# A change to a kernel

A Trainium2 kernel in raw Bass. Each change is traced through the code before it is run; then its result is given, and at the end why.

## The inputs

From the reference program:

~~~python
kernel_name = 'mk_adj_preln_d2_adj_r2_905e27'
~~~

The reference program's inputs, by name, type and shape:

~~~text
x: float32 [3327, 256]
adj: float32 [3327, 3327]
L0_gnn_W: float32 [256, 256]
L0_gnn_b: float32 [256]
L1_gnn_W1: float32 [256, 64]
L1_gnn_W2: float32 [64, 64]
L1_gnn_W3: float32 [256, 64]
L1_gnn_U1: float32 [2, 256, 256]
L1_gnn_U2: float32 [2, 256, 256]
L1_gnn_U3: float32 [2, 256, 256]
L1_gnn_gamma: float32 [256]
L1_gnn_beta: float32 [256]
~~~

## The kernel

This version passes the check below. Parts that the changes do not touch are left out, as marked.

~~~python
import concourse.bass as bass
from concourse.bass import OrderedEngineSet
from concourse import mybir
from contextlib import ExitStack
FP32 = mybir.dt.float32
BF16 = mybir.dt.bfloat16
FP16 = mybir.dt.float16
I32 = mybir.dt.int32
ALU = mybir.AluOpType
ACT = mybir.ActivationFunctionType
AX = mybir.AxisListType
P = 128
N = 3327
D = 256
DA = 64
DC = D // P
NT = (N + P - 1) // P
NP = NT * P
# ... lines 19 to 21 left out
DMA = 16
# ... lines 23 to 50 left out
FLIP_AT = (12, 14, 18, 21)
HALF_T = NT // 2
HALF_N = HALF_T * P
CHUNK = 512
# ... lines 55 to 62 left out
TEAMS = [(k, min(TEAM, NT - k)) for k in range(0, NT, TEAM)]
NTEAM = len(TEAMS)
TEAM_STARTS = [t0 for t0, _ in TEAMS]
FLIP_P = 4
P_GROUPS = [(k, min(FLIP_P, NT - k)) for k in range(0, NT, FLIP_P)]
NG = len(P_GROUPS)
def graph_layers(nc, x, adj, w0, b0, w1, w2, w3, u1, u2, u3, gamma, beta, out):
    ctx = ExitStack()
    with ctx:
        def sb(name, shape, dt=FP32):
            return ctx.enter_context(nc.sbuf_tensor(name, shape, dt))
        def sem(name):
            return ctx.enter_context(nc.semaphore(name))
        s_dram = nc.dram_tensor("s_scratch", [NT, P, NP], BF16, kind="Internal").ap()
        x1_dram = nc.dram_tensor("x1_scratch", [P, NT * D], FP32, kind="Internal").ap()
        xa_dram = nc.dram_tensor("xa_scratch", [NT, P, D], FP32, kind="Internal").ap()
# ... lines 79 to 88 stand in the diff
        expo = [expo_all[:, b, :] for b in range(2)]
        natural = [expo[b][:, 0:NP // 2].bitcast(BF16) for b in range(2)]
        window = sb("window", [P, NP + 8])
        scraps = sb("scraps", [P, NP], mybir.dt.uint8)
        terms = scraps[:, 0:N]
        flags_row = scraps[0:1, 0:4 * P].bitcast(FP32)
        probs_t = sb("probs_t", [P, NP])
        q_stage = sb("q_stage", [P, P])
        ident_bf = q_stage[:, 0:P // 2].bitcast(BF16)
        zeros_bf = q_stage[:, P // 2:P].bitcast(BF16)
        s_tile = [sb(f"s_tile{b}", [P, NT, P], BF16) for b in range(2)]
# ... lines 100 to 106 left out
        unused = turned[:, :].bitcast(mybir.dt.uint8)[:, 0:N]
        y_tile = sb("y_tile", [P, D])
        y_in = y_tile
        turned_team = [window[:, b * TEAM * D:(b + 1) * TEAM * D] for b in range(2)]
        q_team = [window[:, (2 * D + b * P) * TEAM:(2 * D + (b + 1) * P) * TEAM] for b in range(2)]
        w1_raw = ht[0][:, 0:DC * DA].rearrange("p (c a) -> p c a", c=DC)
        w2_raw = ht[1][0:DA, 0:DA]
        w1_turned = xfb[0:DA, 0:D]
        s_buf = [s_tile[0], s_tile[1]] + [home[:, c0:c0 + NP // 2].bitcast(BF16).rearrange("p (k q) -> p k q", k=NT)
                                          for home, c0 in ((probs_t, (DC + 1) * D), (window, 0))]
        w0_sb = probs_t[:, 0:DC * D].rearrange("p (c n) -> p c n", c=DC)
# ... lines 118 to 123 stand in the diff
        x1_homes = [(home.rearrange("p (t d) -> p t d", t=n), n) for home, n in (
            (expo[0][:, 0:13 * D], 13), (k_all[:, 1, 0:6 * D], 6), (k_all[:, 0, 2 * D:6 * D], 4), (late_home[:, 0:3 * D], 3))]
        x1_tiles = [home[:, i, :] for home, n in x1_homes for i in range(n)]
        ident = sb("ident", [P, P])
        ones_bf = sb("ones_bf", [P, 1], BF16)
        stats = sb("stats", [P, NT, 6])
        mean = sb("mean", [P, NT])
        var = sb("var", [P, NT])
        rstd = sb("rstd", [P, NT])
        row_n = sb("row_n", [P, NT])
        col_n = sb("col_n", [P, NT])
# ... lines 135 to 215 left out
        bank = [ctx.enter_context(nc.psum_tensor(f"bank{i}", [P, 512], FP32)) for i in range(4)]
        lg = [ctx.enter_context(nc.psum_tensor(f"lg{i}", [P, 2 * CHUNK], FP32)) for i in range(2)]
        flip_ps = bank[0:2]
        pv_ps = bank[2]
        s_ps = bank[3]
        conv_ps = [s_ps, lg[1]]
        x_in = [sem(f"x_in_{g}") for g in range(NTEAM)]
# ... lines 223 to 226 left out
        x1_stored = sem("x1_stored")
        xa_in = sem("xa_in")
        x1_in = sem("x1_in")
        out_done = sem("out_done")
        x_pad = sem("x_pad")
        consts_ready = sem("consts_ready")
        var_ready = sem("var_ready")
        std_ready = sem("std_ready")
        moments_x = sem("moments_x")
        deviations_x = sem("deviations_x")
        norm_x = sem("norm_x")
# ... lines 238 to 244 stand in the diff
        high_second = sem("high_second")
        low_second = sem("low_second")
        y_norm = sem("y_norm")
        y_moments = sem("y_moments")
        y_centred = sem("y_centred")
        gamma_in = sem("gamma_in")
        conv_done = sem("conv_done")
        conv_turned = sem("conv_turned")
        conv_turned_out = sem("conv_turned_out")
        proj_done = sem("proj_done")
        s_made = sem("s_made")
# ... lines 256 to 262 left out
        keys_out = sem("keys_out")
        team_stored = [sem(f"team_stored_{b}") for b in range(2)]
        queries_out = sem("queries_out")
        nat_in = [sem(f"nat_in_{n}") for n in range(2)]
# ... lines 267 to 283 left out
        s_in = [[sem(f"s_in_{n}_{b}") for b in range(2)] for n in range(2)]
        q_in = [[sem(f"q_in_{n}_{b}") for b in range(2)] for n in range(2)]
        xa_stored = [[sem(f"xa_stored_{n}_{b}") for b in range(2)] for n in range(2)]
# ... lines 287 to 290 left out
        fb_ready = [sem(f"fb_ready_{n}") for n in range(2)]
        fb_turned = [sem(f"fb_turned_{n}") for n in range(2)]
        lead_ready = sem("lead_ready")
        x_added = sem("x_added")
        lo_ready = [sem(f"lo_ready_{n}") for n in range(2)]
        logits_used = [sem(f"logits_used_{n}") for n in range(2)]
        p_flipped = [sem(f"p_flipped_{n}") for n in range(2)]
        xa_ready = [sem(f"xa_ready_{n}") for n in range(2)]
        y_out = [sem(f"y_out_{n}") for n in range(2)]
        y_done = [sem(f"y_done_{n}") for n in range(2)]
        qk_out = sem("qk_out")
# ... lines 302 to 307 stand in the diff
            (proj_out, 1),
            *[(xa_stored[n][b], DMA) for n in range(2) for b in range(2)],
            *[(y_stored[n], DMA) for n in range(2)],
            (q_stored[1], DMA),
            *[(s_done[n], 2) for n in range(2)],
            *[(fb_ready[n], 1) for n in range(2)],
            *[(fb_turned[n], 1) for n in range(2)],
            *[(lo_ready[n], 1) for n in range(2)],
            *[(logits_used[n], 2) for n in range(2)],
            *[(p_flipped[n], 1) for n in range(2)],
            *[(xa_ready[n], 2) for n in range(2)],
# ... lines 319 to 322 left out
        V, A, G, T = nc.vector, nc.scalar, nc.gpsimd, nc.tensor
# ... lines 324 to 331 left out
        def by_half(t0, n):
            pieces = []
            for h in range(2):
                k0, k1 = max(t0, HALF_T * h), min(t0 + n, HALF_T * (h + 1))
                if k0 < k1:
                    pieces.append((h, k0, k1))
            return pieces
        def stores_of(g):
            return sum(len(by_half(*TEAMS[f])) for f in range(g % 2, g, 2))
        def at(i, j):
            return i * 4 + j, i * 2 + j // 2, j % 2, i + j // 4, j % 4
        def convolve_all(eng, convolve):
            convolve(at(0, 0), at(0, 1), first=True)
            with eng.Fori(0, NT // 4) as i:
                for j in range(1, 5):
                    convolve(at(i, j), at(i, j + 1))
# ... lines 348 to 351 left out
        def tile4(buf, t, part):
            if isinstance(t, int):
                return buf[:, t, part, :]
            return buf[:, bass.ds(t, 1), part:part + 1, :].rearrange("p a q d -> p (a q d)")
        def dram_tile(buf, t):
            return buf[t] if isinstance(t, int) else buf[bass.ds(t, 1)].rearrange("a p n -> (a p) n")
        def flat(ap):
            return ap.rearrange("p a b -> p (a b)")
        block = ctx.enter_context(nc.Block())
        @block.sync
        def _(sp):
            def spread(v):
                return v.rearrange("(a n) -> a n", a=1).broadcast_to([P, D])
            for g, (t0, n) in enumerate(TEAMS):
                full = min(n, NT - 1 - t0)
                sp.dma_start(xcur[:, t0:t0 + full, :], x[t0 * P:(t0 + full) * P, :].rearrange("(t p) d -> p t d", p=P)).then_inc(
                    x_in[g], DMA)
            sp.wait_ge(x_pad, 1)
            sp.dma_start(xcur[0:TAIL, NT - 1, :], x[(NT - 1) * P:N, :]).then_inc(x_in[NTEAM - 1], DMA)
# ... lines 371 to 374 left out
            sp.dma_start(wqk[:, :, 1, :], w3.rearrange("(c p) n -> p c n", p=P)).then_inc(weights_in, DMA)
            def load_u(s):
                for j, u in enumerate((u1, u2, u3)):
                    sp.dma_start(u_sb[:, j, :, :], u[s].rearrange("(c p) n -> p c n", p=P)).then_inc(u_in[s], DMA)
            load_u(0)
            def store_s(tile):
                t, _, _, _, q = tile
                sp.wait_ge(s_made, t + 1)
                sp.dma_start(dram_tile(s_dram, t), flat(s_buf[q][:, :, :])).then_inc(s_stored[q], DMA)
            with sp.Fori(0, NT // 4) as i:
                for j in range(4):
# ... lines 386 to 393 stand in the diff
                    sp.dma_start(q_dram[0, k0:k1].rearrange("t d p -> d t p"),
                                 q_team[g % 2][DA * (1 - h):DA * (2 - h), (k0 - t0) * P:(k1 - t0) * P].rearrange(
                                     "d (t p) -> d t p", p=P)).then_inc(team_stored[g % 2], DMA)
            for q in range(4):
                sp.wait_ge(s_stored[q], DMA * ((NT + 3 - q) // 4 + 1))
            for s in range(2):
                def load_q(m, b):
                    for h in range(2):
                        sp.dma_start(q_tile[b][DA * h:DA * (h + 1), :], dram_tile(q_dram[s], tile_of(m, b))).then_inc(q_in[s][b], DMA)
                if s == 0:
                    for b in range(2):
                        sp.wait_ge(team_stored[b], DMA * stores_of(NTEAM + (NTEAM + b) % 2))
# ... lines 406 to 409 left out
                def load_s(t, m, b):
                    sp.wait_ge(s_done[s], t + 1)
                    sp.dma_start(flat(s_tile[b][:, :, :]), dram_tile(s_dram, tile_of(m, b))).then_inc(s_in[s][b], DMA)
                load_s(0, 0, 0)
                def load_first_result():
# ... lines 415 to 418 left out
                    for home, n in x1_homes:
                        sp.dma_start(flat(home), x1_dram[:, t0 * D:(t0 + n) * D]).then_inc(x1_in, DMA)
# ... lines 421 to 453 left out
                if s == 0:
# ... lines 455 to 458 left out
                    sp.dma_start(xcur[:, :, :], xa_dram.rearrange("t p d -> p t d")).then_inc(xa_in, DMA)
# ... lines 460 to 462 left out
            for half, (t0, t1) in enumerate(((HALVES[0]), (HALVES[1][0], NT - 1))):
                sp.wait_ge(y_norm, half + 1)
                sp.dma_start(out[t0 * P:t1 * P, :].rearrange("(t p) d -> p t d", p=P), y_all[:, t0:t1, :]).then_inc(out_done, DMA)
            sp.wait_ge(y_norm, 3)
            sp.dma_start(out[(NT - 1) * P:N, :], y_all[0:TAIL, NT - 1, :]).then_inc(out_done, DMA)
            sp.wait_ge(out_done, DMA * 3)
        @block.gpsimd
        def _(pool):
            for m in (ident, ident_bf):
                G.memset(m[:, :], 0.0)
            pool.drain()
            for m in (ident, ident_bf):
# ... lines 475 to 480 stand in the diff
                G.memset(ranks[:, rank:rank + 1], float(rank))
            for slot, (of_t, of_one, way) in enumerate(((0.0, 0.0, -1.0), (0.9, 0.0, 1.0), (0.0, CEILING, 1.0), (-0.1035, 0.0, -1.0))):
                G.memset(ends_t[:, slot:slot + 1], of_t)
                G.memset(ends_c[:, slot:slot + 1], of_one)
                G.memset(sides[:, slot:slot + 1], way)
            G.memset(odd[:, :], 0.0)
            G.memset(lead[:, :, :], 0.0)
            for b in range(2):
                G.memset(natural[b][:, N:NP], 0.0)
            G.memset(window[:, N:NP], 0.0)
            G.memset(window[:, NP:NP + 8], -1.0)
            pool.drain()
# ... lines 493 to 498 stand in the diff
                    pool.dma_start(natural[b][0:TAIL, 0:N], adj[(NT - 1) * P:N, :]).then_inc(nat_in[b], DMA)
                else:
                    pool.dma_start(natural[b][:, 0:N], adj[bass.ds(t * P, P), :]).then_inc(nat_in[b], DMA)
            pool.wait_ge(x_in[NTEAM - 2], DMA)
            for t in range(2):
                load_adj(t, 0, t)
# ... lines 505 to 511 stand in the diff
                    load_adj(i * 2 + b, i, b)
            for b in range(2):
                load_adj(NT - 2 + b, NT // 2 - 1, b)
# ... lines 515 to 523 stand in the diff
                pool.wait_ge(y_out[0], t + 2)
                G.tensor_tensor(y_tile[:, :], y_tile[:, :], tile3(xcur, tile_of(m, b)), ALU.add).then_inc(x_added, 1)
            tiles_loop(pool, low_parts)
            def twice(two):
                return two.rearrange("p (a d) -> p a d", a=1).broadcast_to([P, 2, 2])
            def pairs(four):
                return four.rearrange("p (a d) -> p a d", a=2)
            def first_bracket(t, m, b):
                pool.wait_ge(expo_ready[1], t + 1)
                ends, whole = lead[:, b, 8:12], found[:, b, 4:5]
                G.tensor_tensor(aims[:, :], found[:, b, 1:4:2], found[:, b, 6:7].broadcast_to([P, 2]), ALU.add)
                G.tensor_copy(lead[:, b, 4:7], found[:, b, 4:7])
                G.tensor_copy(scalar_points[:, 0:4:2], found[:, b, 0:4:2])
                G.tensor_scalar(ends, ends_t[:, :], whole, None, ALU.mult)
                G.tensor_scalar(span[:, :], found[:, b, 0:4:2], AIM[1] + GUARD, None, ALU.mult)
                pool.drain()
                G.tensor_tensor(ends, ends, ends_c[:, :], ALU.add)
                G.tensor_tensor(aims[:, :], aims[:, :], span[:, :], ALU.add)
                pool.drain()
                G.tensor_scalar(scalar_points[:, 1:4:2], aims[:, :], -1.0, None, ALU.mult)
                pool.drain()
                for r in range(2):
                    G.tensor_scalar(picked[:, r, 0:4], sides[:, :], scalar_points[:, 2 * r + 1:2 * r + 2], 0.0, ALU.mult, ALU.is_gt)
                    G.tensor_scalar(left_out[:, r, :], sides[:, :], scalar_points[:, 2 * r + 1:2 * r + 2], 0.0, ALU.mult, ALU.is_le)
                pool.drain()
                for r in range(2):
                    G.tensor_tensor(pairs(picked[:, r, 4:8]), pairs(picked[:, r, 0:4]), twice(scalar_points[:, 2 * r:2 * r + 2]), ALU.mult)
                for r in range(2):
                    G.tensor_tensor(ends, ends, left_out[:, r, :], ALU.mult)
                    pool.drain()
                    G.tensor_tensor(ends, ends, picked[:, r, 4:8], ALU.add)
                    pool.drain()
                G.tensor_tensor(span[:, :], lead[:, b, 10:12], lead[:, b, 8:10], ALU.subtract)
                pool.drain()
                G.tensor_copy(lead[:, b, 2:3], span[:, 1:2])
                G.tensor_tensor(lead[:, b, 1:2], span[:, 0:1], lead[:, b, 11:12], ALU.mult).then_inc(lead_ready, 1)
            def centre_result(t, m, b):
                pool.wait_ge(y_moments, t + 1)
                y = tile3(y_all, tile_of(m, b))
                G.tensor_tensor(y, y, mean[:, bass.ds(tile_of(m, b), 1)].broadcast_to([P, D]), ALU.add)
                pool.drain()
                G.tensor_tensor(y, y, gamma_sb, ALU.mult).then_inc(y_centred, 1)
# ... lines 566 to 573 left out
        @block.scalar
        def _(act):
            def deviation_x(g):
                t0, n = TEAMS[g]
                act.wait_ge(moments_x, g + 1)
                A.activation(rstd[:, t0:t0 + n], var[:, t0:t0 + n], ACT.Sqrt).then_inc(deviations_x, 1)
            deviation_x(0)
            for g, (t0, n) in enumerate(TEAMS):
                if g + 1 < NTEAM:
                    deviation_x(g + 1)
                act.wait_ge(norm_x, g + 1)
# ... lines 585 to 591 stand in the diff
                if g == 1:
                    act.wait_ge(s_stored[q], DMA * (c + 1))
                act.wait_ge(adj_flipped, t * NA + g + 9)
                A.activation(flat(s_buf[q][:, k0:k0 + n, :]), flip_ps[1][:, :].bitcast(BF16)[:, 0:n * P], ACT.Copy).then_inc(adj_moved_s, 1)
            def turned_out(t):
                act.wait_ge(conv_turned, t + 1)
                A.activation(flat(xt[:, :, :]), pv_ps[:, 0:D], ACT.Copy).then_inc(conv_turned_out, 1)
            def multiplied_weights():
                act.wait_ge(w1_flipped, 1)
                A.activation(w1_turned, pv_ps[0:DA, 0:D], ACT.Copy).then_inc(w1_moved, 1)
                act.wait_ge(w12_done, 1)
                for slot in (0, 2):
                    last = A.activation(wqk[:, :, slot, :], lg[1][:, CHUNK:CHUNK + DC * DA].rearrange("p (c a) -> p c a", c=DC), ACT.Copy)
                last.then_inc(w12_out, 1)
            def convolve(tile, after, first=False):
                t, _, b, _, _ = tile
                if not first:
                    turned_out(t - 1)
                if after is not None:
                    for g in range(1, NA, 2):
                        move_flipped(after, g)
                act.wait_ge(conv_done, t + 1)
                A.activation(y_tile[:, :], conv_ps[b][:, 0:D], ACT.Copy)
                A.activation(row_n[:, bass.ds(t, 1)], conv_ps[b][:, D:D + 1], ACT.Copy).then_inc(conv_out, 1)
                if first:
                    multiplied_weights()
            for g in range(1, NA, 2):
                move_flipped(at(0, 0), g)
            convolve_all(act, convolve)
            convolve(at(NT // 4, 1), None)
            turned_out(NT - 1)
            act.wait_ge(s_stored[3], DMA * (NT // 4 + 1))
            def query_key(t, m, b):
                k_rows, q_rows = slice(DA * b, DA * (b + 1)), slice(DA * (1 - b), DA * (2 - b))
                act.wait_ge(qk_step, t + 1)
                A.activation(k_all[k_rows, 1, bass.ds(m * P, P)], flip_ps[0][k_rows, 0:P], ACT.Copy)
                act.wait_ge(q_stored[1], DMA * (t + 1))
                A.activation(q_stage[q_rows, :], flip_ps[0][q_rows, 0:P], ACT.Copy).then_inc(qk_out, 1)
            def store_query(t, m, b):
                act.wait_ge(qk_out, t + 2)
                act.dma_start(dram_tile(q_dram[1], tile_of(m, b)), q_stage[DA * (1 - b):DA * (2 - b), :]).then_inc(q_stored[1], DMA)
            def deviation(g):
# ... lines 634 to 639 stand in the diff
                if g >= 2:
                    act.wait_ge(team_stored[g % 2], DMA * stores_of(g))
                for h, k0, k1 in by_half(t0, n):
                    rows, cols = slice(DA * (1 - h), DA * (2 - h)), slice((k0 - t0) * P, (k1 - t0) * P)
                    last = A.activation(q_team[g % 2][rows, cols], flip_ps[g % 2][rows, cols], ACT.Copy)
                last.then_inc(queries_out, 1)
            deviation(0)
            for g, (t0, n) in enumerate(TEAMS):
                if g + 1 < NTEAM:
                    deviation(g + 1)
                act.wait_ge(norm_ready, g + 1)
                for t in range(t0, t0 + n):
# ... lines 652 to 664 stand in the diff
                def exponentials(t, b):
                    act.wait_ge(logits_copied[s], t + 1)
                    A.activation(expo[b][:, 0:N], expo[b][:, 0:N], ACT.Exp, bias=neg_max[b],
                                 accum_out=total[b])
                    act.drain()
                    A.activation(first[:, :], total[b].bitcast(I32), ACT.Copy, scale=FIRST_T[s], bias=FIRST[s] * BITS)
                    A.activation(slack[b], total[b], ACT.Copy, scale=1.0 - NUCLEUS)
                    A.activation(target[b], total[b], ACT.Copy, scale=NUCLEUS)
                    act.drain()
                    A.activation(tried[b][0].bitcast(I32), centre[b], ACT.Identity, scale=FIRST_MEAN[s] * BITS,
                                 bias=first[:, :])
                    A.activation(bias[:, :], slack[b].bitcast(I32), ACT.Copy, scale=SCALAR_POWER[s],
                                 bias=SCALAR_POWER[s] * (SCALAR_AIM[s] * BITS - 256.0 * BITS))
                    act.drain()
                def refine(b, r):
# ... lines 680 to 684 left out
                    A.activation(neg_count[:, :], signs[:, :], ACT.Copy, scale=-0.5, bias=-N / 2.0 - GUARD)
# ... lines 686 to 697 left out
                def diffused(t, m, b):
# ... lines 699 to 702 left out
                    A.activation(xfb[:, 0:D], s_ps[:, 0:D], ACT.Copy, scale=row_inv[:, bass.ds(tile_of(m, b), 1)])
                    last = A.activation(xfb[:, D:2 * D], s_ps[:, 0:D] if s == 0 else s_ps[:, D:2 * D], ACT.Copy,
                                        scale=col_inv[:, bass.ds(tile_of(m, b), 1)])
                    if s == 0:
                        act.drain()
                        last = A.activation(tile4(both, tile_of(m, b), 0), xfb[:, :], ACT.Copy)
                    last.then_inc(fb_ready[s], 1)
                def step(t, m, b):
                    more = not (isinstance(t, int) and t >= NT - 2)
                    for g, (k0, n) in enumerate(P_GROUPS):
                        act.wait_ge(p_flipped[s], t * NG + g + 2)
                        A.activation(probs_t[:, k0 * P:(k0 + n) * P], flip_ps[g % 2][:, 0:n * P], ACT.Copy).then_inc(p_moved[s], 1)
# ... lines 715 to 723 left out
                    A.activation(ht[b][:, :], pv_ps[:, 0:D], ACT.Copy, scale=kept_inv[b]).then_inc(xa_ready[s], 1)
# ... lines 725 to 732 left out
                    A.activation(flat(xfbt[:, :, :]), flip_ps[1][:, :], ACT.Copy)
                    A.activation(flat(xt[:, :, :]), pv_ps[:, D:2 * D], ACT.Copy).then_inc(x_t_ready[s], 1)
# ... lines 735 to 741 left out
                    if s == 0:
                        act.wait_ge(y_stored[0], DMA * (t + 1))
                        A.activation(y_tile[:, :], pv_ps[:, 0:D], ACT.Copy).then_inc(y_out[0], 1)
                    else:
                        y, column = tile3(y_all, tile_of(m, b)), bass.ds(tile_of(m, b), 1)
                        A.activation(y, pv_ps[:, 0:D], ACT.Copy, accum_out=y_sum[:, :]).then_inc(y_out[1], 1)
                        act.drain()
                        A.activation(mean[:, column], y_sum[:, :], ACT.Copy, scale=-1.0 / D)
                        act.drain()
                        A.activation(turned[:, 0:D], y, ACT.Square, bias=mean[:, column], accum_out=var[:, column]).then_inc(y_moments, 1)
                for t in range(2):
                    exponentials(t, t)
                    for r in range(EVALS_SCALAR[s]):
                        refine(t, r)
                diffused(0, 0, 0)
                tiles_loop(act, step)
            act.wait_ge(var_ready, 2)
            A.activation(rstd[:, NT - 1:NT], rstd[:, NT - 1:NT], ACT.Sqrt).then_inc(std_ready, 1)
        @block.tensor
# ... lines 761 to 767 stand in the diff
                for c in range(DC):
                    last = T.transpose(pv_ps[:, c * P:(c + 1) * P], y_tile[:, c * P:(c + 1) * P], ident[:, :])
                last.then_inc(conv_turned, 1)
            def project(t):
                pe.wait_ge(conv_turned_out, t + 1)
                for c in range(DC):
                    last = T.matmul(pv_ps[:, D:2 * D], xt[:, c, :], w0_sb[:, c, :], start=(c == 0), stop=(c == DC - 1))
                last.then_inc(proj_done, 1)
            def multiply_weights():
                for c in range(DC):
                    last = T.transpose(pv_ps[0:DA, c * P:(c + 1) * P], w1_raw[:, c, :], ident[:, :])
                last.then_inc(w1_flipped, 1)
                pe.wait_ge(w1_moved, 1)
# ... lines 781 to 795 stand in the diff
                    last = T.transpose(view[:, k * P:(k + 1) * P], natural[b][:, (k0 + k) * P:(k0 + k + 1) * P], ident_bf[:, :])
                last.then_inc(adj_flipped, 1)
            def convolve(tile, after, first=False):
                t, _, b, _, q = tile
                pe.wait_ge(adj_moved_v, (t + 1) * (NA // 2) + 1)
                pe.wait_ge(adj_moved_s, (t + 1) * (NA // 2) + 1)
                for k in range(NT):
                    if first and k in TEAM_STARTS:
                        pe.wait_ge(low_first, TEAM_STARTS.index(k) + 1)
                    if not first and k == TURN_AT:
# ... lines 806 to 828 stand in the diff
            def query_key(b):
                for c in range(DC):
                    last = T.matmul(flip_ps[0][:, 0:P], flat(wqk[:, c, 1 - b:3 - b, :]), xt[:, c, :], start=(c == 0), stop=(c == DC - 1))
                last.then_inc(qk_step, 1)
            pe.wait_ge(w12_out, 1)
            for g, (t0, n) in enumerate(TEAMS):
                pe.wait_ge(tile_ready, t0 + n)
                if g >= 2:
                    pe.wait_ge(first_x, g - 1)
                for j in range(n):
                    for c in range(DC):
                        last = T.transpose(lg[g % 2][:, (c * n + j) * P:(c * n + j + 1) * P], xcur[:, t0 + j, c * P:(c + 1) * P],
# ... lines 841 to 843 left out
                if g >= 2:
                    pe.wait_ge(keys_out, g - 1)
                    pe.wait_ge(queries_out, g - 1)
                for h, k0, k1 in by_half(t0, n):
                    for c in range(DC):
                        last = T.matmul(flip_ps[g % 2][:, (k0 - t0) * P:(k1 - t0) * P], flat(wqk[:, c, 1 - h:3 - h, :]),
# ... lines 850 to 852 left out
            pe.wait_ge(queries_out, NTEAM)
            pe.wait_ge(low_second, NTEAM)
            for s in range(2):
                r0, r1 = DA * s, DA * (s + 1)
                def logits(t, b, uses, chunks):
                    pe.wait_ge(q_in[s][b], DMA * 2 * uses)
                    for c in chunks:
                        c0, w = LOGIT_CHUNKS[c]
                        pe.wait_ge(logits_used[s], t * NL + c + 1)
                        for h in range(2):
                            last = T.matmul(lg[c % 2][:, h * CHUNK:h * CHUNK + w], q_tile[b][DA * h:DA * (h + 1), :],
                                            k_all[DA * h:DA * (h + 1), s, c0:c0 + w], start=True, stop=True)
                        last.then_inc(logits_ready[s], 1)
                def turn_kept(t, b):
                    pe.wait_ge(xa_ready[s], t + 3)
                    for c in range(DC):
                        last = T.transpose(pv_ps[:, D + c * P:D + (c + 1) * P], ht[b][:, c * P:(c + 1) * P], ident[:, :])
                    last.then_inc(x_turned[s], 1)
# ... lines 871 to 882 stand in the diff
                    more = not (isinstance(t, int) and t >= NT - 2)
                    if more:
                        logits(t + 2, b, m + 2, LOGITS_EARLY)
                    pe.wait_ge(probs_ready[s], t + 1)
                    for g, (k0, n) in enumerate(P_GROUPS):
                        if g >= 2:
                            pe.wait_ge(p_moved[s], t * NG + g - 1)
                        for k in range(n):
                            last = T.transpose(flip_ps[g % 2][:, k * P:(k + 1) * P],
                                               window[:, (k0 + k) * P:(k0 + k + 1) * P], ident[:, :])
                        last.then_inc(p_flipped[s], 1)
# ... lines 894 to 896 left out
                    for g, (k0, n) in enumerate(P_GROUPS):
                        if g >= NG - 2:
                            pe.wait_ge(p_moved[s], t * NG + g + 1)
                        for k in range(k0, k0 + n):
                            last = T.matmul(pv_ps[:, 0:D], probs_t[:, k * P:(k + 1) * P], xcur[:, k, :], start=(k == 0),
# ... lines 902 to 904 left out
                    for c in range(2 * DC):
                        last = T.transpose(flip_ps[1][:, c * P:(c + 1) * P], xfb[:, c * P:(c + 1) * P], ident[:, :])
# ... lines 907 to 914 left out
                    if s == 1:
                        pe.wait_ge(y_loaded[1], DMA * (t + 1))
                        T.matmul(pv_ps[:, 0:D], ident[:, :], y_in[:, :], start=True, stop=False)
                    for j, turned_part in enumerate((xfbt[:, 0:DC, :], xfbt[:, DC:2 * DC, :], xt[:, :, :])):
                        for c in range(DC):
                            last = T.matmul(pv_ps[:, 0:D], turned_part[:, c, :], u_sb[:, j, c, :], start=(s == 0 and j == 0 and c == 0),
# ... lines 921 to 934 left out
        def _(dve):
            for slots, count in free_slots:
                dve.sem_inc(slots, count)
            V.memset(xcur[:, NT - 1, :], 0.0).then_inc(x_pad, 1)
            def over_tiles(row, n):
                return row.rearrange("p (a d) -> p a d", a=1).broadcast_to([P, n, D])
            def moments_of(src, g):
                t0, n = TEAMS[g]
                cols = slice(t0, t0 + n)
                for t in range(t0, t0 + n):
                    V.bn_stats(stats[:, t, :], src[:, t, :])
                dve.drain()
                V.tensor_tensor(mean[:, cols], stats[:, cols, 1], stats[:, cols, 4], ALU.add)
                V.tensor_tensor(rstd[:, cols], stats[:, cols, 1], stats[:, cols, 4], ALU.subtract)
# ... lines 949 to 956 left out
            def input_moments(g):
                dve.wait_ge(x_in[g], DMA * (2 if g == NTEAM - 1 else 1))
                moments_of(xcur, g).then_inc(moments_x, 1)
# ... lines 960 to 968 left out
            for g in range(NTEAM):
                if g + 1 < NTEAM:
                    input_moments(g + 1)
                input_normaliser(g)
            dve.drain()
            dve.wait_ge(consts_ready, 1)
            dve.wait_ge(weights_in, DMA * 5)
            def move_flipped(tile, g):
                t, _, _, c, q = tile
                k0, n = ADJ_GROUPS[g]
                if g == 0:
# ... lines 980 to 985 stand in the diff
                                            in1=pv_ps[:, D:2 * D], op0=ALU.mult, op1=ALU.add).then_inc(proj_out, 1)
            def with_loops(tile):
                t, _, _, _, q = tile
                dve.wait_ge(conv_done, t + 1)
                V.tensor_tensor(tile3(s_buf[q], t), tile3(s_buf[q], t), ident_bf[:, :], ALU.add).then_inc(s_made, 1)
            def convolve(tile, after, first=False):
                if not first:
# ... lines 993 to 1001 stand in the diff
            V.tensor_copy(col_n[:, :], lg[0][:, 0:NT])
            dve.drain()
            V.tensor_copy(deg_inv[:, :], col_n[:, :])
            dve.drain()
            V.tensor_tensor(deg_inv[:, NT - 1:NT], deg_inv[:, NT - 1:NT], ident[:, P - 1:P], ALU.add)
            dve.drain()
            V.reciprocal(deg_inv[:, :], deg_inv[:, :])
            V.tensor_scalar(real_row[:, :], ident[:, P - 1:P], -1.0, 1.0, ALU.mult, ALU.add)
            dve.drain()
            def inverse_sums():
# ... lines 1012 to 1016 left out
            def result_moments(g):
                t0, n = TEAMS[g]
                for t in range(t0, t0 + n):
                    V.scalar_tensor_tensor(out=x1_all[:, t, :], in0=x1_all[:, t, :], scalar=deg_inv[:, t:t + 1], in1=xcur[:, t, :],
                                           op0=ALU.mult, op1=ALU.add)
                dve.drain()
                moments_of(x1_all, g).then_inc(moments, 1)
# ... lines 1024 to 1030 left out
            def keys(g):
                t0, n = TEAMS[g]
                dve.wait_ge(projected, g + 1)
                for h, k0, k1 in by_half(t0, n):
                    rows = slice(DA * h, DA * (h + 1))
                    last = V.tensor_scalar(k_all[rows, 0, (k0 - HALF_T * h) * P:(k1 - HALF_T * h) * P],
                                           flip_ps[g % 2][rows, (k0 - t0) * P:(k1 - t0) * P], 1.0, None, ALU.mult, ALU.add,
                                           accum_out=rest[rows, g:g + 1])
                last.then_inc(keys_out, 1)
            V.memset(rest[:, 0:NTEAM], 0.0)
            dve.drain()
            result_moments(0)
            for g in range(NTEAM):
                if g == 1:
                    with_loops(at(NT // 4, 1))
                    projected_out(NT - 1)
                    dve.drain()
# ... lines 1048 to 1056 stand in the diff
            keys(NTEAM - 1)
            dve.drain()
            def exps(b, c0, c1):
                if isinstance(b, int):
                    return expo_all[:, b, c0:c1]
                return expo_all[:, bass.ds(b, 1), c0:c1].rearrange("p a n -> p (a n)")
            def exps_of_halves(b, c0, c1):
                halves = expo_all[:, :, :].rearrange("p a (h n) -> p a h n", h=2)
                if isinstance(b, int):
                    return halves[:, b, :, c0:c1]
                return halves[:, bass.ds(b, 1), :, c0:c1].rearrange("p a h n -> p (a h) n")
# ... lines 1068 to 1077 left out
            for s in range(2):
                def copy_logits(t, b, chunks):
                    for c in chunks:
                        c0, w = LOGIT_CHUNKS[c]
                        dve.wait_ge(logits_ready[s], t * NL + c + 1)
                        V.tensor_scalar(exps_of_halves(b, c0, c0 + w),
                                             lg[c % 2][:, :].rearrange("p (h n) -> p h n", h=2)[:, :, 0:w], 1.0, None, ALU.mult, ALU.max,
# ... lines 1085 to 1090 left out
                    V.tensor_scalar(of_two(centre_all, b), exps(b, N, N + 1), top[:, :], MEAN_LEAST, ALU.subtract, ALU.max)
# ... lines 1092 to 1101 left out
                def interpolate():
                    V.tensor_tensor(reach[:, :], bracket[:, 2:4], bracket[:, 0:2], ALU.subtract)
# ... lines 1104 to 1110 left out
                def evaluate(b):
# ... lines 1112 to 1114 left out
                    if s == 0:
                        V.scalar_tensor_tensor(out=weight[:, :], in0=under[:, :].bitcast(I32), scalar=float(UNDER_LEAST),
                                               in1=goal.bitcast(I32), op0=ALU.max, op1=ALU.subtract)
# ... lines 1118 to 1122 left out
                    V.tensor_tensor(point[:, 1:2], under[:, :], goal, ALU.subtract)
# ... lines 1124 to 1182 left out
                def rank(b):
# ... lines 1184 to 1207 left out
                    V.scalar_tensor_tensor(out=astray[:, :], in0=past[:, 0:1], scalar=1.0, in1=past[:, picks - 1:picks],
                                           op0=ALU.add, op1=ALU.subtract)
# ... lines 1210 to 1271 left out
                def step(t, m, b):
# ... lines 1273 to 1311 left out
                    with dve.If(dve.snap(left) < 1):
                        dve.nop()
                    with dve.Else():
# ... lines 1315 to 1332 left out
                        with dve.While(left):
# ... lines 1334 to 1349 left out
                            V.scalar_tensor_tensor(out=window[:, 0:N], in0=window[:, 0:N], scalar=0.0, in1=exps(b, 0, N),
                                                   op0=ALU.max, op1=ALU.subtract, accum_out=kept[:, :])
# ... lines 1352 to 1358 left out
                if s == 0:
                    V.tensor_reduce(out=k_sums[:, :], in_=rest[:, 0:NTEAM], axis=AX.X, op=ALU.add)
                else:
                    dve.wait_ge(qk_out, NT + 1)
                    V.tensor_reduce(out=k_sums[:, :], in_=k_all[:, 1, 0:HALF_N - 1], axis=AX.X, op=ALU.add)
                    dve.drain()
                    V.tensor_tensor(k_sums[0:DA, :], k_sums[0:DA, :], k_all[0:DA, 1, HALF_N - 1:HALF_N], ALU.add)
# ... lines 1366 to 1368 left out
                V.tensor_scalar(k_all[DA:P, s, HALF_N - 1:HALF_N], k_sums[DA:P, :], k_other[DA:P, :], 1.0 / N, ALU.add,
# ... lines 1370 to 1389 left out
            def finish(t):
                return V.scalar_tensor_tensor(out=y_all[:, t, :], in0=y_all[:, t, :], scalar=rstd[:, t:t + 1], in1=x1_tiles[t],
# ... lines 1392 to 1398 left out
            V.tensor_scalar(y_all[:, NT - 1, :], y_all[:, NT - 1, :], mean[:, NT - 1:NT], None, ALU.add)
            dve.drain()
            V.tensor_tensor(y_all[:, NT - 1, :], y_all[:, NT - 1, :], gamma_sb, ALU.mult)
# ... lines 1402 to 1421 left out
~~~

## The check

Each version is built for the chip and then run in the instruction-level simulator with its race detector on. The run must end, and the outputs must be finite and agree with the reference within bounds. A version can fail by a data race, a semaphore race, a deadlock, NaN or inf, wrong values, a read of memory that it has not written, or a refusal by the build. The simulator fills memory that was never written with NaN and refuses most reads of bytes that still belong to an earlier tile. The race detector takes semaphore waits and drains, with what follows from them, as order. Queue order serves between TensorE's matmuls and transposes, except in the row-tile case below; on another engine it does not order a compute instruction's write after an earlier compute instruction's read, whatever the distance. It also counts as data races, when nothing orders them, two engines on one PSUM bank and 32-partition quadrant, reads included; two matmuls from different row tiles of one tiling mode into one bank and quadrant; and two Pool instructions in which different Q7 cores both read or both write the same 16 partitions, the cores being counted from each operand's start partition. A wait on an engine's compute instruction covers its earlier compute instructions. Most reads of SBUF or PSUM bytes last written under another tensor's name are refused, padding included.

## Change 1, to the kernel above

~~~diff
--- before.py
+++ after.py
@@ -79,10 +79,10 @@
         q_dram = nc.dram_tensor("q_scratch", [2, NT, DA, P], FP32, kind="Internal").ap()
         y_dram = nc.dram_tensor("y_scratch", [NT, P, D], FP32, kind="Internal").ap()
         xcur = sb("xcur", [P, NT, D])
-        parts = sb("parts", [P, NT, 2, D], FP16)
+        parts = sb("parts", [P, NT, 2 * D + 2], FP16)
         both = sb("both", [P, NT, 2, 2 * D], FP16)
         k_all = sb("k_t", [P, 2, HALF_N])
-        y_all = parts[:, :, :, :].rearrange("p t a d -> p (t a d)").bitcast(FP32).rearrange("p (t d) -> p t d", t=NT)
+        y_all = parts[:, :, :].rearrange("p t a -> p (t a)").bitcast(FP32).rearrange("p (t d) -> p t d", t=NT)[:, :, 0:D]
         x1_all = both[:, 0:NT // 2, :, :].rearrange("p t a d -> p (t a d)").bitcast(FP32).rearrange(
             "p (t d) -> p t d", t=NT)
         expo_all = sb("expo", [P, 2, NP])
@@ -118,6 +118,7 @@
         b0_sb = probs_t[:, DC * D:(DC + 1) * D]
         wqk = sb("wqk", [P, DC, 3, DA])
         u_sb = sb("u_sb", [P, 3, DC, D])
+        col_acc = k_all[:, 1, :].bitcast(BF16)
         gamma_sb = k_all[:, 0, 0:D]
         beta_sb = k_all[:, 0, D:2 * D]
         late_home = s_tile[0][:, :, :].rearrange("p k q -> p (k q)").bitcast(FP32)
@@ -238,7 +239,7 @@
         high_first = sem("high_first")
         low_first = sem("low_first")
         cols_done = sem("cols_done")
-        x1_ready = sem("x1_ready")
+        col_added = sem("col_added")
         moments = sem("moments")
         deviations = sem("deviations")
         norm_ready = sem("norm_ready")
@@ -302,6 +303,7 @@
         free_slots = [
             *[(s_stored[n], DMA) for n in range(4)],
             (adj_flipped, 8),
+            (col_added, 2),
             (adj_moved_v, 1),
             (adj_moved_s, 1),
             (conv_out, 1),
@@ -386,8 +388,6 @@
                     store_s(at(i, j))
             for j in range(NT % 4):
                 store_s(at(NT // 4, j))
-            sp.wait_ge(x1_ready, 1)
-            sp.dma_start(x1_dram, flat(x1_all)).then_inc(x1_stored, DMA)
             for g, (t0, n) in enumerate(TEAMS):
                 sp.wait_ge(queries_out, g + 1)
                 for h, k0, k1 in by_half(t0, n):
@@ -475,6 +475,7 @@
                 G.affine_select(out=m[:, :], in_=m[:, :], compare_op=ALU.not_equal, fill=1.0, base=0,
                                 pattern=[[-1, P]], channel_multiplier=1)
             G.memset(ones_bf[:, :], 1.0)
+            G.memset(parts[:, :, 2 * D:2 * D + 2], 1.0)
             G.memset(zeros_bf[:, :], 0.0)
             G.memset(ceiling[:, :], CEILING)
             for rank in range(8):
@@ -493,6 +494,7 @@
             pool.nop().then_inc(consts_ready, 1)
             def load_adj(t, m, b):
                 pool.wait_ge(adj_flipped, (t - 1) * NA + 8)
+                pool.wait_ge(col_added, t + 1)
                 if is_last(t):
                     G.memset(natural[b][:, :], 0.0)
                     pool.drain()
@@ -505,7 +507,7 @@
             for g, (t0, n) in enumerate(TEAMS):
                 pool.wait_ge(high_first, g + 1)
                 for t in range(t0, t0 + n):
-                    last = G.tensor_tensor(parts[:, t, 1, :], x1_all[:, t, :], parts[:, t, 0, :], ALU.subtract)
+                    last = G.tensor_tensor(parts[:, t, D:2 * D], x1_all[:, t, :], parts[:, t, 0:D], ALU.subtract)
                 last.then_inc(low_first, 1)
             with pool.Fori(1, NT // 2 - 1) as i:
                 for b in range(2):
@@ -515,9 +517,9 @@
             for g, (t0, n) in enumerate(TEAMS):
                 pool.wait_ge(high_second, g + 1)
                 for t in range(t0, t0 + n):
-                    last = G.tensor_tensor(parts[:, t, 1, :], xcur[:, t, :], parts[:, t, 0, :], ALU.subtract)
+                    last = G.tensor_tensor(parts[:, t, D:2 * D], xcur[:, t, :], parts[:, t, 0:D], ALU.subtract)
                 last.then_inc(low_second, 1)
-            pool.wait_ge(x1_stored, DMA)
+            pool.wait_ge(x1_stored, DMA * NTEAM)
             def low_parts(t, m, b):
                 pool.wait_ge(fb_ready[0], t + 2)
                 G.tensor_tensor(tile4(both, tile_of(m, b), 1), xfb[:, :], tile4(both, tile_of(m, b), 0), ALU.subtract).then_inc(lo_ready[0], 1)
@@ -585,7 +587,7 @@
                 for t in range(t0, t0 + n):
                     A.activation(x1_all[:, t, :], xcur[:, t, :], ACT.Relu, scale=rstd[:, t:t + 1], bias=mean[:, t:t + 1])
                 act.drain()
-                A.activation(parts[:, t0:t0 + n, 0, :], x1_all[:, t0:t0 + n, :], ACT.Copy).then_inc(high_first, 1)
+                A.activation(parts[:, t0:t0 + n, 0:D], x1_all[:, t0:t0 + n, :], ACT.Copy).then_inc(high_first, 1)
             def move_flipped(tile, g):
                 t, _, _, c, q = tile
                 k0, n = ADJ_GROUPS[g]
@@ -634,6 +636,7 @@
                 t0, n = TEAMS[g]
                 act.wait_ge(moments, g + 1)
                 A.activation(rstd[:, t0:t0 + n], var[:, t0:t0 + n], ACT.Sqrt).then_inc(deviations, 1)
+                act.dma_start(x1_dram[:, t0 * D:(t0 + n) * D], flat(x1_all[:, t0:t0 + n, :])).then_inc(x1_stored, DMA)
             def queries(g):
                 t0, n = TEAMS[g]
                 act.wait_ge(projected, g + 1)
@@ -652,13 +655,13 @@
                     A.activation(xcur[:, t, :], x1_all[:, t, :], ACT.Relu, scale=rstd[:, t:t + 1], bias=mean[:, t:t + 1]).then_inc(
                         tile_ready, 1)
                 act.drain()
-                A.activation(parts[:, t0:t0 + n, 0, :], xcur[:, t0:t0 + n, :], ACT.Copy).then_inc(high_second, 1)
+                A.activation(parts[:, t0:t0 + n, 0:D], xcur[:, t0:t0 + n, :], ACT.Copy).then_inc(high_second, 1)
                 act.wait_ge(first_turned, g + 1)
                 A.activation(turned_team[g % 2][:, 0:n * D], lg[g % 2][:, 0:n * D], ACT.Copy).then_inc(first_x, 1)
                 if g > 0:
                     queries(g - 1)
             queries(NTEAM - 1)
-            act.wait_ge(x1_stored, DMA)
+            act.wait_ge(x1_stored, DMA * NTEAM)
             for s in range(2):
                 act.drain()
                 r0, r1 = DA * s, DA * (s + 1)
@@ -761,7 +764,6 @@
         def _(pe):
             pe.wait_ge(consts_ready, 1)
             pe.wait_ge(weights_in, DMA * 5)
-            T.matmul(lg[0][:, 0:NT], zeros_bf[:, :], zeros_bf[:, 0:NT], start=True, stop=True)
             def turn_convolved(t):
                 pe.wait_ge(conv_out, t + 2)
                 pe.wait_ge(proj_out, t + 1)
@@ -781,15 +783,17 @@
                 for c in range(DC):
                     last = T.matmul(lg[1][:, CHUNK + c * DA:CHUNK + (c + 1) * DA], w1_turned[:, c * P:(c + 1) * P], w2_raw, start=True, stop=True)
                 last.then_inc(w12_done, 1)
-            def count_columns(tile):
-                _, m, b, _, _ = tile
-                pe.wait_ge(nat_in[b], DMA * (m + 1))
+            def count_columns():
+                pe.wait_ge(col_added, NT + 2)
                 for k in range(NT):
-                    T.matmul(lg[0][:, k:k + 1], natural[b][:, k * P:(k + 1) * P], ones_bf[:, :], start=False, stop=True,
-                             skip_group_check=True)
+                    last = T.matmul(lg[0][:, k:k + 1], col_acc[:, k * P:(k + 1) * P], ones_bf[:, :], start=True, stop=True,
+                                    skip_group_check=True)
+                last.then_inc(cols_done, 1)
             def flip(tile, g):
-                t, _, b, _, _ = tile
+                t, m, b, _, _ = tile
                 k0, n = ADJ_GROUPS[g]
+                if g == 0:
+                    pe.wait_ge(nat_in[b], DMA * (m + 1))
                 pe.wait_ge(adj_moved_s if g % 2 else adj_moved_v, t * (NA // 2) + g // 2 + 1)
                 view = flip_ps[g % 2][:, :].bitcast(BF16)
                 for k in range(n):
@@ -806,23 +810,18 @@
                         turn_convolved(t - 1)
                     if not first and k == PROJECT_AT:
                         project(t - 1)
-                    if after is not None and k == FLIP_AT[0]:
-                        count_columns(after)
                     if after is not None and k in FLIP_AT:
                         flip(after, FLIP_AT.index(k))
-                    for part in range(2):
-                        T.matmul(conv_ps[b][:, 0:D], s_buf[q][:, k, :], parts[:, k, part, :], start=(k == 0 and part == 0),
-                                 stop=(k == NT - 1 and part == 1), skip_group_check=True)
-                    last = T.matmul(conv_ps[b][:, D:D + 1], s_buf[q][:, k, :], ones_bf[:, :], start=False, stop=(k == NT - 1),
-                                    skip_group_check=True)
+                    T.matmul(conv_ps[b][:, 0:D], s_buf[q][:, k, :], parts[:, k, 0:D], start=(k == 0), stop=False, skip_group_check=True)
+                    last = T.matmul(conv_ps[b][:, 0:D + 1], s_buf[q][:, k, :], parts[:, k, D:2 * D + 1], start=False,
+                                    stop=(k == NT - 1), skip_group_check=True)
                 last.then_inc(conv_done, 1)
                 if first:
                     multiply_weights()
-            count_columns(at(0, 0))
             for g in range(NA):
                 flip(at(0, 0), g)
             convolve_all(pe, convolve)
-            T.matmul(lg[0][:, 0:NT], zeros_bf[:, :], zeros_bf[:, 0:NT], start=False, stop=True, skip_group_check=True).then_inc(cols_done, 1)
+            count_columns()
             convolve(at(NT // 4, 1), None)
             turn_convolved(NT - 1)
             project(NT - 1)
@@ -871,12 +870,13 @@
                 def diffuse(t, b, uses, kept=None):
                     pe.wait_ge(s_in[s][b], DMA * uses)
                     pe.wait_ge(fb_ready[s], t + 1)
-                    width, src = (D, parts) if s == 0 else (2 * D, both)
+                    width = D if s == 0 else 2 * D
                     for k in range(NT):
                         if kept is not None and k == KEPT_AT:
                             turn_kept(*kept)
                         for part in range(2):
-                            last = T.matmul(s_ps[:, 0:width], s_tile[b][:, k, :], src[:, k, part, :],
+                            moving = parts[:, k, part * D:(part + 1) * D] if s == 0 else both[:, k, part, :]
+                            last = T.matmul(s_ps[:, 0:width], s_tile[b][:, k, :], moving,
                                             start=(k == 0 and part == 0), stop=(k == NT - 1 and part == 1))
                     last.then_inc(s_done[s], 1)
                 def step(t, m, b):
@@ -980,6 +980,11 @@
                     dve.wait_ge(s_stored[q], DMA * (c + 1))
                 dve.wait_ge(adj_flipped, t * NA + g + 9)
                 V.tensor_copy(flat(s_buf[q][:, k0:k0 + n, :]), flip_ps[0][:, :].bitcast(BF16)[:, 0:n * P]).then_inc(adj_moved_v, 1)
+            def add_columns(tile):
+                _, m, b, _, _ = tile
+                dve.wait_ge(nat_in[b], DMA * (m + 1))
+                dve.drain()
+                V.tensor_tensor(col_acc, col_acc, natural[b][:, :], ALU.add).then_inc(col_added, 1)
             def projected_out(t):
                 dve.wait_ge(proj_done, t + 1)
                 V.scalar_tensor_tensor(out=tile3(x1_all, t), in0=b0_sb[:, :], scalar=row_n[:, bass.ds(t, 1)],
@@ -993,9 +998,13 @@
                     projected_out(tile[0] - 1)
                 for g in range(0, NA, 2):
                     move_flipped(after, g)
+                    if g == 0:
+                        add_columns(after)
                 with_loops(tile)
+            V.memset(col_acc, 0.0)
             for g in range(0, NA, 2):
                 move_flipped(at(0, 0), g)
+            add_columns(at(0, 0))
             convolve_all(dve, convolve)
             projected_out(NT - 2)
             dve.wait_ge(cols_done, 1)
@@ -1048,9 +1057,6 @@
                     inverse_sums()
                 if g + 1 < NTEAM:
                     result_moments(g + 1)
-                    if g + 2 == NTEAM:
-                        dve.drain()
-                        dve.nop().then_inc(x1_ready, 1)
                 normaliser(g)
                 if g > 0:
                     keys(g - 1)
~~~

### Trace

1. The diff in order.
 - `parts` becomes [P, 26, 514] FP16 (104 bytes more per partition); `y_all` becomes a stride-257 FP32 view cut to 0:256.
 - `col_acc` is a BF16 view of `k_all[:, 1, :]`.
 - Semaphore `x1_ready` goes; `col_added` comes, seeded with 2.
 - SP loses the single store of `x1_all`; ACT gains one store per team in `deviation(g)`. Pool and ACT now wait `DMA * NTEAM`.
 - Pool sets `parts[:, :, 2D:2D+2]` to 1.0; `load_adj` waits on `col_added`; the low and high parts are re-indexed.
 - PE: both zero matmuls into `lg[0]` go; `count_columns` runs once from `col_acc`; `flip` waits on `nat_in`; the row count joins the low-part matmul.
 - DVE: `add_columns`, a memset of `col_acc`, and the removal of a drain and nop.

2. Layout of `parts`. A row is 514 FP16 = 1028 bytes, so tile t starts at 1028t, a multiple of 4, and the FP32 view is aligned. 26·514 FP16 bitcast give 26·257 FP32, so `(t d)` with t=26 gives d=257, cut to 256. Does the strided `y_all` break the one-tile views? `tile4` already flattens size-1 dims whose strides are not packed (`"p a q d -> p (a q d)"` on one part of `both`). The definition of `tile3` is left out; the output DMAs use a plain 3-D slice, which stays legal.

3. The ones column. `G.memset(parts[:, :, 2 * D:2 * D + 2], 1.0)` stands before `pool.drain()` and `pool.nop().then_inc(consts_ready, 1)`; PE begins with `pe.wait_ge(consts_ready, 1)`. Before the convolution ends, later writers touch 0:D (ACT) and D:2D (Pool) only. The bytes are written, ordered and never overwritten before the convolution ends.

4. The fused row count. For k=0 the first matmul, `start=(k == 0)`, writes columns 0..255 of `conv_ps[b]`. The Trainium skill's PSUM page says such a matmul clears the bits of the whole 2 KiB bank over the written quadrants. The second, `conv_ps[b][:, 0:D + 1]` with start=False, adds the low part in 0..255 and overwrites column 256, whose bit is clear. For k=1..25 both add. The last has `stop=(k == NT - 1)` over all 257 columns. Width 257 fits one bank, in `s_ps` and in the first bank of `lg[1]`. The moving operand is FP16 against BF16 weights, as the high part already is. Column 256 receives sum of s times 1, the same value as before.

5. The count of `col_added`. `add_columns(at(0, 0))`, then `convolve(at(0,0), at(0,1))`, then i=0..5, j=1..4 with `after` = tiles 2..25: 26 additions in all. The final value is 2+26 = 28 = `NT + 2`, which is what `count_columns` awaits. Pool for tile t waits t+1: t=0 needs 1, t=1 needs 2 (both from the seed), t=2 needs 3, i.e. tile 0 added; t=25 needs 26, i.e. tile 23 added. So a reload of `natural[b]`, and the memset in `is_last`, follows the DVE read of tile t-2. `adj_flipped` covers the PE read likewise.

6. `nat_in[b]` has two waiters, PE in `flip` at g=0 and DVE. Could the next load's increment meet an older wait? That load needs `adj_flipped` of the tile (after the PE wait) and `col_added` of it (after the DVE wait), so neither wait can be met by it. `m` for j=4 is 2i+2 with b=0, matching tile 4i+4.

7. A cycle? DVE does `move_flipped(after, 0)`, then `add_columns(after)`, then `move_flipped(after, 2)`, then `with_loops(tile)`. The addition needs only the load already consumed by flip 0. PE flip g=2 needs `adj_moved_v` from g=0, which is before the addition. The load of tile 2 follows Pool's low-part loop, which depends on ACT's `high_first`, not on any later tile. No cycle appears.

8. `col_acc` contents. DVE memsets it, moves tile 0, drains inside `add_columns`, then adds; every later addition drains first, so the in-place read and write chain is ordered. `natural[b][:, N:NP]` is zeroed by Pool and drained before the DMA whose semaphore is awaited, so the pad column is defined. Each partition adds at most 26 entries; if they are 0 or 1, as a count implies, BF16 holds the sums exactly. The input generator is not printed. `with_loops` already adds into BF16 with the same instruction.

9. Who else uses `k_all[:, 1, :]`? ACT's `query_key` writes it after `qk_step`, issued by PE after `count_columns`; DVE's key sums and mean and PE's `logits` use it at s=1, later still; `keys` writes row 0; gamma and beta lie in row 0; the `x1_homes` load comes late. The name of the tensor is the same, `k_t`, so no stale-name read arises.

10. `count_columns` writes `lg[0][:, k:k + 1]` for k=0..25 with start=True each. Clearing bits leaves the data of the other columns, and each column is finished by its one matmul. DVE copies after `cols_done`, attached to the last matmul. PE's next write to `lg[0]` awaits `tile_ready`, which depends on DVE's normaliser after that copy. No bank conflict.

11. The stores of x1. TEAM of 4 fits `lg[g % 2][:, 0:n * D]`, giving seven teams. ACT waits `moments >= g+1`, which covers team g's `scalar_tensor_tensor` and its drain, then stores `x1_all[:, t0:t0 + n, :]`. Tile 25, written by `projected_out(NT - 1)` at g=1, lies in the last team, whose moments come later. `x1_all` is first overwritten by `tile4(both, ...)` writes on ACT and Pool, each behind the full total of 112, so seven DMAs on one semaphore are harmless to these waits. The SP lines just before the reload are left out; the reload itself is behind work that follows ACT's full wait.

12. The drain that went. At g=5 it stood between `result_moments(6)` and `normaliser(5)`; for g=0..4 the same pair runs without it, behind ACT's `deviations`. The drain belonged to the `x1_ready` signal, which `moments` replaces.

13. Space: growth is 104 bytes against a total that cannot be formed, since many allocations are left out. The semaphore count is unchanged.

14. Weighed: no printed line shows a fault. The riskiest new access is DVE's read of `natural[b]` against Pool's reload, closed by `pool.wait_ge(col_added, t + 1)`; next is column 256 accumulating without its own start, closed by the bank-wide clear at k=0. Residual doubt lies in SBUF space and the unseen uses of `y_all`. The forecast is a pass.

Verdict before the run: it passes the check (chance of passing: 78 in 100).

### Result

The version failed with a data race.

~~~text
PsumBankConflict: PSUM bank conflict (core 0): Activation READ(bank1) and the earlier DVE READ(bank1) both use PSUM bank 1, partitions 64-95, and nothing orders them: the earlier instruction is DVE instruction #336 and engine Activation is only synchronized with DVE instructions through #334.
Prior Instruction I-4360 : DVE TensorScalarPtr out=[dt.float32@k_t_set+212992:[[3328, 64], [1, 384]], dt.float32@rest_set+8195:[[128, 64], [1, 1]]] in=[dt.float32@bank1_set+32896:[[512, 64], [1, 384]], 1] op0=AluOpType.mult reverse0=False op1=AluOpType.add reverse1=False apply_transpose=False is_tensor_scalar_addr=False is_scalar_tensor_tensor=False is_tensor_tensor_scan=False negate_second_output=False  update:S[keys_out]++1
Current Instruction I-1021 : ACT Activation wait:S[team_stored_1]>=16 out=[dt.float32@window_set+216064:[[3336, 64], [1, 128]]] in=[dt.float32@bank1_set+32768:[[512, 64], [1, 128]], 0, 1, 0] func=ActivationFunctionType.Copy 
~~~

## Trying a fix

The prior line is DVE reading `bank1`, partitions 64 up, columns 128:512; the current line is ACT reading the same partitions, columns 0:128. `HALF_T` is 13, so team 3 (tiles 12 to 15) straddles the halves: `keys(3)`, h=1, and `queries(3)`, h=0, share rows 64:128 of `flip_ps[1]`. Other teams use opposite rows. ACT's `team_stored_1>=16` counts team 1's store. SP formerly issued it after `x1_ready`, which DVE signalled at g=5, after `keys(3)` at g=4. Removing `sp.wait_ge(x1_ready, 1)` cut that order. `projected` orders only PE before both readers. The repair here puts one reader after the other. A wait on `keys_out` in `queries`, for a team of two pieces, covers both halves and keeps the per-team stores.

~~~diff
--- before.py
+++ after.py
@@ -641,4 +641,6 @@
                 t0, n = TEAMS[g]
                 act.wait_ge(projected, g + 1)
+                if len(by_half(t0, n)) > 1:
+                    act.wait_ge(keys_out, g + 1)
                 if g >= 2:
                     act.wait_ge(team_stored[g % 2], DMA * stores_of(g))
~~~

For team 3 the wait is `keys_out >= 4`, reached by `keys(3)`, whose last instruction covers both pieces. DVE gets there at g=4 after `normaliser(4)`; ACT issued `deviation(4)` at g=3, so no printed cycle forms. The increment by `keys(4)` follows a drain in `result_moments(6)`. No space or semaphore is added. The remaining risk is another order that `x1_ready` supplied, or a fault in code not reached before; a pass is more likely. Chance of passing: 74 in 100.

The patched version passed the check.

The pass confirms that `keys_out` supplies the missing order; the patched version was not run on a chip. The patch cures the fault: team 3 is the only split team, and both its pieces needed the order. It gives up the overlap of `queries(3)` with `keys(3)` and keeps the per-team stores. The forecast's absence of a cycle rests partly on the left-out body of `normaliser`. The code shows no other split team to mend.

## Why change 1 failed

The deciding rule is in the check and on the Trainium skill's PSUM page: two engines on one bank and quadrant must be ordered, reads included, even at disjoint columns.

That page measured ScalarE and VectorE reads in overlap raising `PSUM_COLLISION` and mostly returning wrong data, so on a chip an overlap of these two reads would be expected to raise that error and spoil the data; this kernel was not run on a chip.

The trace in hindsight. Step 12 went wrong: "The drain belonged to the `x1_ready` signal, which `moments` replaces." `moments` replaces the signal only for storing `x1_all`. It does not reach SP's query stores, which the deleted `sp.wait_ge(x1_ready, 1)` had also held back.

Step 1 listed the lost store without that wait, and step 11 checked the new stores, their data and their semaphore total. No step asked what the wait ordered further down SP's queue.

Step 10's "No bank conflict" was tested for `lg[0]` only; the two readers of `flip_ps` were never compared. `by_half(12, 4)`, with `DA * h` against `DA * (1 - h)`, would have shown them on the same rows.

Step 14's "no printed line shows a fault" is therefore false. The step 5 counts hold.

To carry over. When a change deletes a wait from a queue, follow every later access and increment on that queue, and the increments to their waiters, and check that every pair of accesses which the wait had ordered is still ordered where it must be, such as conflicting accesses to the same bytes, and any two engines on one PSUM bank and quadrant, reads included. Work out by hand any group that straddles a partition split.
